# A change to a kernel

A Trainium2 kernel in raw Bass. Each change is traced through the code before it is run; then its result is given, and at the end why.

## The inputs

From the reference program:

~~~python
kernel_name = 'mk_decoder_postln_d4_seqx_r8_d1dc69'
~~~

The reference program's inputs, by name, type and shape:

~~~text
x: float32 [8, 128, 128]
ctx_1024: float32 [8, 128, 128]
mask_Bx1xSxS2_bk1: bool [8, 1, 128, 128]
L0_attn_Wk: float32 [128, 128]
L0_attn_Wv: float32 [128, 128]
L0_attn_Wr: float32 [128, 128]
L0_attn_time_decay: float32 [128]
L0_attn_time_first: float32 [128]
L0_xattn_gamma_media: float32 [128]
L0_xattn_beta_media: float32 [128]
L0_xattn_gamma_lat: float32 [128]
L0_xattn_beta_lat: float32 [128]
L0_xattn_Wq: float32 [128, 1024]
L0_xattn_bq: float32 [1024]
L0_xattn_Wkv: float32 [128, 2048]
L0_xattn_bkv: float32 [2048]
L0_xattn_Wo: float32 [1024, 128]
L0_xattn_bo: float32 [128]
L0_ffn_router_w: float32 [8, 128]
L0_ffn_w13: float32 [8, 128, 512]
L0_ffn_w2: float32 [8, 256, 128]
L1_attn_rot_w: float32 [3, 128]
L1_attn_scale: float32 [1]
L1_attn_bias: float32 []
L1_xattn_Wq: float32 [128, 128]
L1_xattn_bq: float32 [128]
L1_xattn_Wk: float32 [128, 128]
L1_xattn_bk: float32 [128]
L1_xattn_Wv: float32 [128, 128]
L1_xattn_bv: float32 [128]
L1_xattn_Wo: float32 [128, 128]
L1_xattn_bo: float32 [128]
L1_ffn_w_gate: float32 [384, 128]
L1_ffn_w_up: float32 [384, 128]
L1_ffn_w_down: float32 [128, 384]
L2_attn_mix_k: float32 [1, 1, 128]
L2_attn_mix_v: float32 [1, 1, 128]
L2_attn_mix_r: float32 [1, 1, 128]
L2_attn_W_key: float32 [128, 128]
L2_attn_W_value: float32 [128, 128]
L2_attn_W_receptance: float32 [128, 128]
L2_attn_W_output: float32 [128, 128]
L2_attn_time_decay: float32 [16]
L2_attn_time_first: float32 [16]
L2_xattn_wq: float32 [128, 128]
L2_xattn_bq: float32 [128]
L2_xattn_wk: float32 [128, 128]
L2_xattn_bk: float32 [128]
L2_xattn_wv: float32 [128, 128]
L2_xattn_bv: float32 [128]
L2_xattn_wo: float32 [128, 128]
L2_xattn_bo: float32 [128]
L2_ffn_ln1_w: float32 [128]
L2_ffn_ln2_w: float32 [128]
L2_ffn_wq: float32 [128, 128]
L2_ffn_wk: float32 [128, 64]
L2_ffn_wv: float32 [128, 64]
L2_ffn_wo: float32 [128, 128]
L2_ffn_router_w: float32 [128, 8]
L2_ffn_w_gate: float32 [8, 128, 448]
L2_ffn_w_up: float32 [8, 128, 448]
L2_ffn_w_down: float32 [8, 448, 128]
L3_attn_A_log: float32 [64]
L3_attn_WB: float32 [64, 128]
L3_attn_WC: float32 [128, 64]
L3_attn_D: float32 [128]
L3_attn_Wg: float32 [64, 128]
L3_attn_bg: float32 [64]
L3_attn_Wout: float32 [128, 128]
L3_attn_bout: float32 [128]
L3_attn_gamma: float32 [128]
L3_attn_beta: float32 [128]
L3_ffn_router_w: float32 [160, 128]
L3_ffn_expert_bias: float32 [160]
L3_ffn_w_gate: float32 [160, 64, 128]
L3_ffn_w_down: float32 [160, 128, 64]
L3_ffn_w_gate_shared: float32 [64, 128]
L3_ffn_w_down_shared: float32 [128, 64]
~~~

## The kernel

This version passes the check below. Parts that the changes do not touch are left out, as marked.

~~~python
from contextlib import ExitStack
import concourse.bass as bass
from concourse import mybir
F32 = mybir.dt.float32
F32R = mybir.dt.float32r
BF16 = mybir.dt.bfloat16
U8 = mybir.dt.uint8
ALU = mybir.AluOpType
ACT = mybir.ActivationFunctionType
AX = mybir.AxisListType
P = 128
B = 8
T = B * P
HALF = T // 2
HB = B // 2
NH, HD = 16, 8
VA = HD + 1
XH = 8
E = 8
# ... lines 20 to 25 left out
QMAX = 32767.0
# ... lines 27 to 52 left out
PIECES = ["x0_wq", "m0_router", "headmask", "l2_mk", "f2_ln1", None]
PIECE_ENDS = [PACK_AT[n][0] if n else PACK_COLS for n in PIECES]
# ... lines 55 to 60 stand in the diff
PARTS_COLS = 4 * RING + 6 * T + 4 * HALF
def program(nc, xT_in, ctxT_in, ctx_in, mask_in, pack_in, sel8_in, sel160_in, caus_in, identb_in,
            m0_up_in, m0_down_in, m2_up_in, m2_down_in, m3_in, out):
    ctx = ExitStack()
    with ctx:
        def sb(name, shape, dt=F32):
            return ctx.enter_context(nc.sbuf_tensor(name, shape, dt))
        sems = {}
        def S(name):
            if name not in sems:
                sems[name] = ctx.enter_context(nc.semaphore(name))
            return sems[name]
        ps = ctx.enter_context(nc.psum_tensor("ps", [P, 8, 512], F32))
        pack = sb("pack", [P, PACK_COLS])
        def W(name, lo=0, n=None):
            at, cols = PACK_AT[name]
            return pack[:, at + lo:at + (cols if n is None else lo + n)]
        xT = sb("xT", [P, T])
        ctxT = sb("ctxT", [P, T])
        ctx_tm = sb("ctx_tm", [P, T])
# ... lines 81 to 86 left out
        hsum = sb("hsum", [P, T])
        sq = sb("sq", [P, T])
        rstd = sb("rstd", [P, T])
        small = sb("small", [P, 64])
# ... lines 91 to 96 stand in the diff
            parts = overlaid.enter_context(nc.sbuf_tensor("parts", [P, PARTS_COLS], F32R))
        arena = sb("arena", [P, ARENA])
        def A(lo, *shape):
            n = 1
            for s in shape:
                n *= s
            v = arena[:, lo:lo + n]
            if len(shape) == 2:
                v = v.rearrange("p (a b) -> p a b", a=shape[0])
            elif len(shape) == 3:
                v = v.rearrange("p (a b c) -> p a b c", a=shape[0], b=shape[1])
            elif len(shape) == 4:
                v = v.rearrange("p (a b c d) -> p a b c d", a=shape[0], b=shape[1], c=shape[2])
            return v
        def half(buf, p):
            return buf[:, p * HALF:(p + 1) * HALF]
        def bank(n):
            return ps[:, n, :]
        ident = W("ident")
        def linked(eng, name):
            count = [0]
            def link(ins):
                count[0] += 1
                ins.then_inc(S(name), 1)
                eng.wait_ge(S(name), count[0])
            return link
        def piece(eng, name):
            n = next(i for i, e in enumerate(PIECE_ENDS) if PACK_AT[name][0] < e)
            eng.wait_ge(S(f"pack_{n}"), 16)
        block = ctx.enter_context(nc.Block())
        NORMS = ["ctx", "0", "lat", "1", "2", "3", "4", "5", "6", "7", "rms1", "rms2", "8", "inner", "9", "10", "11"]
        def nth(tag, p):
            return 2 * NORMS.index(tag) + p + 1
        def wait_x(eng, l, p=1):
            if l == 0:
                eng.wait_ge(S("x_loaded"), 16)
            else:
                eng.wait_ge(S("x_ready"), 2 * (l - 1) + p + 1)
        def norm_deviations(pe, src, ready, d_bank=2):
            for p in range(2):
                ready(p)
                nc.tensor.matmul(bank(d_bank + p), W("center"), half(src, p), start=True, stop=True).then_inc(S("norm_d"), 1)
        def norm_tensor(pe, tag, src, ready):
            norm_deviations(pe, src, ready)
            norm_mean(pe, tag)
        def norm_mean(pe, tag, var_bank=4):
            for p in range(2):
                pe.wait_ge(S("norm_sq"), nth(tag, p))
# ... lines 145 to 156 stand in the diff
                    nc.scalar.activation(half(rstd, p), bank(var_bank + p), ACT.Sqrt, bias=eps5).then_inc(S("norm_root"), 1)
                log_tables()
            for p in range(2):
                if root:
                    act.wait_ge(S("norm_root"), p + 1)
                else:
                    act.wait_ge(S("norm_var"), nth(tag, p))
                nc.scalar.activation(half(rstd, p), half(rstd, p) if root else bank(var_bank + p), ACT.Ln,
                                     bias=0.0 if root else eps5 if eps is None else eps).then_inc(S("norm_ln"), 1)
# ... lines 166 to 188 stand in the diff
        x_m = A(12288, XH, P)
        x_u = A(13312, XH, P)
        x_c = A(14336, XH)
        x_qs = A(14400, 2, XH, P)
        x_kvts = A(16960, 2, 2, P)
        x_p = A(17472, 2, 4, 2 * P)
        x_pt = A(19520, 2, 2, 512)
# ... lines 196 to 202 stand in the diff
        a_v = A(18432, B, NH, VA)
        a_vflat = A(18432, B * NH * VA)
# ... lines 205 to 209 left out
        a_oT = a_q
# ... lines 211 to 254 left out
        q_w = A(25024, 36, 32)
        q_wT = A(26176, 9, P)
# ... lines 257 to 261 left out
        q_up = A(3456, 3 * T)
        q_gate = A(6528, 3 * T)
        q_sig = A(9600, 3 * T)
        q_col = small[:, 24:29]
        q_s = small[:, 32:37]
        q_i = small[:, 40:45]
        ones1 = sb("ones1", [1, P])
        q_top = sb("q_top", [1, 8])
# ... lines 270 to 273 left out
        r_k = A(21632, T)
# ... lines 275 to 280 left out
        r_dec = small[:, 48:49]
        r_u = small[:, 49:50]
        r_e = small[:, 50:51]
# ... lines 284 to 290 stand in the diff
        d_s = A(1024, T)
        d_w = small[:, 52:53]
        d_e = small[:, 53:54]
# ... lines 294 to 307 left out
        def credited(eng, *names):
            for name in names:
                eng.sem_inc(S(name), CREDIT.get(name, 1))
# ... lines 311 to 341 left out
        def narrow_tensor(pe, t, qsrc, rope, mask, wo, done="y_ready"):
# ... lines 343 to 407 left out
            if not rope:
                wait("_q_ready", 2)
            scores(0, 1, 0)
# ... lines 411 to 421 stand in the diff
                for h in heads[p]:
                    scaled(a_kb[:, h, lo:hi], a_k[:, lo:hi], W("headmask")[:, h:h + 1]).then_inc(R(t, f"_kb{p}"), 1)
        def narrow_keys_scalar(act, t, bk):
            for p in range(2):
                waits(act, t)("_kproj", p + 1)
                nc.scalar.activation(half(a_k, p), bank(6 + p), ACT.Identity, bias=bk).then_inc(R(t, "_k_ready"), 1)
# ... lines 428 to 436 left out
        def narrow_scalar(act, t, rope, bv, scale, bq=None, meanwhile=None):
            wait = waits(act, t)
            credited_once(act, t, "_pt")
            if not rope:
                for p in range(2):
                    wait("_qproj", p + 1)
                    if p == 0:
                        for b in range(2):
                            nc.scalar.activation(a_qs[:, b], ps[:, 2, b * P:(b + 1) * P], ACT.Identity, bias=bq).then_inc(R(t, "_slices"), 1)
# ... lines 446 to 486 left out
        def narrow_vector(dve, t, meanwhile=None):
# ... lines 488 to 582 left out
        def route_vector(dve, t, zterm, link):
# ... lines 584 to 609 left out
            for k in range(3):
                part = m_parts[:, :, k:3 * E:3]
# ... lines 612 to 772 left out
        def _(sp):
# ... lines 774 to 788 left out
            sp.dma_start(ctx_tm[:, :], ctx_in).then_inc(S("ctxtm_loaded"), 16)
# ... lines 790 to 801 left out
            for p in range(2):
                sp.wait_ge(S("x_ready"), 2 * (LAYERS - 1) + p + 1)
                sp.dma_start(half(out, p), half(xT, p)).then_inc(S("stored"), 16)
            sp.wait_ge(S("stored"), 32)
        @block.tensor
        def _(pe):
# ... lines 808 to 810 left out
            for p in range(2):
                mm(bank(2 + p), W("l0_wk"), half(xT, p), start=True, stop=True).then_inc(S("l0_mm"), 1)
# ... lines 813 to 821 stand in the diff
            residual_norm_tensor(pe, 0)
            piece(pe, "x0_wq")
            pe.wait_ge(S("norm_out"), 2)
            for h in range(XH):
                ins = mm(ps[:, 6 + h // 4, (h % 4) * P:(h % 4 + 1) * P], W("x0_wq", h * P, P), W("x0_wk", h * P, P),
# ... lines 827 to 836 stand in the diff
            for h in range(XH):
                ins = mm(ps[:, 7, 0:1], W("x0_wo", h * P, P), W("x0_bv", h, 1), start=(h == 0), stop=(h == XH - 1), skip_group_check=True)
            ins.then_inc(S("x0_mw"), 1)
            pe.wait_ge(S("norm_out"), 4)
            pe.wait_ge(S("x0_u"), 2)
# ... lines 842 to 852 left out
            pe.wait_ge(S("x0_q0"), XH)
            pe.wait_ge(S("x0_q1"), XH)
# ... lines 855 to 887 left out
            x_scores(0, 1, 0)
# ... lines 889 to 898 stand in the diff
            pe.wait_ge(S("consts"), 64)
            wait_x(pe, 2)
            route_tensor(pe, "m0", xT)
# ... lines 902 to 906 left out
            for p in range(2):
                mm(bank(p), g_rot[:, 0, :], half(xT, p), start=True, stop=True).then_inc(S("l1_mm"), 1)
                mm(bank(2 + p), g_rot[:, 1, :], half(xT, p), start=True, stop=True).then_inc(S("l1_mm"), 1)
# ... lines 910 to 935 left out
            for p in range(2):
# ... lines 937 to 939 left out
                ins.then_inc(S("y_ready"), 1)
# ... lines 941 to 944 left out
            narrow_tensor(pe, "x1", xT, False, maskb, W("x1_wo"))
# ... lines 946 to 959 stand in the diff
            largest(0)
            pe.wait_ge(S("f1_xq"), 1)
            for k in range(2):
                for c in range(3):
                    for p in range(2):
# ... lines 965 to 976 stand in the diff
            residual_norm_tensor(pe, 5)
            narrow_keys_tensor(pe, "x2")
            piece(pe, "l2_wk")
            for p in range(2):
                for k, (name, src) in enumerate((("l2_wk", r_k), ("l2_wv", r_v), ("l2_wr", r_r))):
                    pe.wait_ge(S("l2_mix"), 3 * p + k + 1)
                    mm(bank(2 * k + p), W(name), half(src, p), start=True, stop=True).then_inc(S("l2_mm"), 1)
                waits(pe, "x2")("_k_ready", p + 1)
                pe.wait_ge(S("l2_ek"), p + 1)
# ... lines 986 to 994 stand in the diff
            narrow_tensor(pe, "x2", xT, False, None, W("x2_wo"))
            residual_norm_tensor(pe, 7)
            norm_mean(pe, "rms1")
            piece(pe, "f2_wq")
# ... lines 999 to 1004 left out
            for p in range(2):
                wait_x(pe, 9, 1)
# ... lines 1007 to 1033 stand in the diff
            for b in range(B):
                ins = mm(ps[:, 2 + b // 3, (b % 3) * NE:(b % 3 + 1) * NE], xT[:, b * P:(b + 1) * P], W("m3_router"),
                         start=True, stop=True, skip_group_check=True)
            ins.then_inc(R("m3", "_logits"), 1)
            for p in range(2):
                mm(ps[0:64, 6 + p, :], W("m3_sgate"), half(xT, p), start=True, stop=True).then_inc(S("m3_shared"), 1)
# ... lines 1040 to 1089 left out
        def _(act):
            A_ = nc.scalar.activation
            act.wait_ge(S("filled"), 4)
            piece(act, "l0_td")
            A_(d_e, W("l0_td"), ACT.Exp).then_inc(S("l0_e"), 1)
            for p in range(2):
                act.wait_ge(S("l0_mm"), 2 * p + 2)
                A_(bank(4 + p), bank(4 + p), ACT.Sigmoid).then_inc(S("l0_sig"), 1)
# ... lines 1098 to 1108 stand in the diff
            for n in range(0, 2 * XH, 2):
                h, p = n % XH, n // XH
                act.wait_ge(S("x0_qmm"), n + 1)
                A_(half(x_q[:, h, :], p), bank(4 + n % 4), ACT.Identity, bias=x_c[:, h:h + 1]).then_inc(S("x0_q0"), 1)
            def x_exps(v, w, first=False):
# ... lines 1114 to 1116 left out
                for i in range(4):
                    A_(x_p[:, v, i, :], ps[:, 2 * v + i // 2, (i % 2) * 256:(i % 2 + 1) * 256], ACT.Exp,
                       bias=x_nm[:, v, i:i + 1], accum_out=x_sum[:, v, i:i + 1]).then_inc(S("x0_p"), 1)
            def x_outputs(b, v, w):
                act.wait_ge(S("x0_weighed"), w + 1)
                A_(x_q[:, 4 * v:4 * v + 4, bass.ds(b * P, P)], bank(6 + v).rearrange("p (h t) -> p h t", h=4),
                   ACT.Copy).then_inc(S("x0_o"), 1)
            def x_body(i, final):
                for k in range(4):
                    w = 4 * i + k
                    act.wait_ge(S("x0_turned"), w + 1)
                    A_(x_pt[:, k % 2, 0, :], bank(4), ACT.Copy).then_inc(S("x0_ptA"), 1)
# ... lines 1129 to 1135 left out
            x_exps(0, 0, True)
            x_exps(1, 1, True)
# ... lines 1138 to 1144 stand in the diff
            act.wait_ge(S("l1_norm"), 1)
            A_(g_n2, g_n, ACT.Ln).then_inc(S("l1_log"), 1)
            act.wait_ge(S("l1_log"), 1)
            A_(g_n, g_n2, ACT.Exp, scale=-0.5).then_inc(S("l1_root"), 1)
# ... lines 1149 to 1151 left out
            for p in range(2):
                act.wait_ge(S("l1_mm"), 3 * p + 1)
                A_(half(g_q, p), bank(p), ACT.Copy).then_inc(S("l1_qv"), 1)
                act.wait_ge(S("l1_mm"), 3 * p + 3)
                A_(g_v[:, HB * p:HB * (p + 1), :], bank(4 + p).rearrange("p (b d) -> p b d", b=HB), ACT.Copy).then_inc(S("l1_qv"), 1)
            narrow_spread_scalar(act, "x1", range(13, NH), range(13, NH))
            for p in range(2):
                act.wait_ge(S("l1_z"), p + 1)
                A_(g_z[:, HB * p:HB * (p + 1), :], g_z[:, HB * p:HB * (p + 1), :], ACT.Exp).then_inc(S("l1_e"), 1)
            for p in range(2):
                act.wait_ge(S("l1_turned"), p + 1)
                A_(g_pt[:, HB * p:HB * (p + 1), :], bank(p).rearrange("p (b d) -> p b d", b=HB), ACT.Copy).then_inc(S("l1_pt"), 1)
            narrow_values_scalar(act, "x1", 4)
            for p in range(2):
                act.wait_ge(S("l1_in"), p + 1)
                A_(g_in[:, HB * p:HB * (p + 1)], g_in[:, HB * p:HB * (p + 1)], ACT.Ln).then_inc(S("l1_log"), 1)
                act.wait_ge(S("l1_log"), p + 2)
                A_(g_in[:, HB * p:HB * (p + 1)], g_in[:, HB * p:HB * (p + 1)], ACT.Exp, scale=-0.5).then_inc(S("l1_root"), 1)
# ... lines 1170 to 1179 stand in the diff
                    A_(dst[:, n * HALF:(n + 1) * HALF], bank(2 + n), ACT.Copy).then_inc(S("f1_up_gate"), 1)
            for c in range(3):
                act.wait_ge(S("f1_gq"), c + 2)
                A_(q_sig[:, c * T:(c + 1) * T], q_gate[:, c * T:(c + 1) * T], ACT.Sigmoid).then_inc(S("f1_sig"), 1)
            for m, (scale, bias) in enumerate(((q_i[:, 2:3], round_up), (1.0, round_down))):
                for c in range(3):
# ... lines 1186 to 1192 stand in the diff
            A_(r_e, W("l2_td"), ACT.Exp).then_inc(S("l2_decay"), 1)
            A_(r_u, W("l2_tf"), ACT.Exp).then_inc(S("l2_decay"), 1)
            act.wait_ge(S("l2_decay"), 2)
            A_(r_dec, r_e, ACT.Exp, scale=-1.0).then_inc(S("l2_decay"), 1)
            for p in range(2):
                act.wait_ge(S("l2_mm"), 3 * p + 1)
                A_(half(r_ek, p), bank(p), ACT.Exp).then_inc(S("l2_ek"), 1)
            for p in range(2):
                act.wait_ge(S("l2_mm"), 3 * p + 3)
                A_(half(r_sig, p), bank(4 + p), ACT.Sigmoid).then_inc(S("l2_sig"), 1)
# ... lines 1203 to 1212 stand in the diff
            narrow_values_scalar(act, "f2", 6)
            narrow_spread_scalar(act, "f2", (), range(5, 10))
            narrow_scalar(act, "f2", True, None, SCALE8, meanwhile=lambda: narrow_spread_scalar(act, "f2", (), range(10, 12)))
# ... lines 1216 to 1220 left out
            norm_scalar(act, "8")
            A_(s_a, W("l3_alog"), ACT.Exp).then_inc(S("l3_a"), 1)
            for p in range(2):
# ... lines 1224 to 1236 stand in the diff
                A_(t_p[:, 3 * k:min(3 * k + 3, B), :], t_p[:, 3 * k:min(3 * k + 3, B), :], ACT.Sigmoid).then_inc(S("m3_prob"), 1)
            for p in range(2):
                act.wait_ge(S("m3_shared"), p + 1)
                A_(half(t_sh, p)[0:64, :], ps[0:64, 6 + p, :], ACT.Silu).then_inc(S("m3_sact"), 1)
            act.wait_ge(S("m3_route"), 4)
            for b in range(HB):
                A_(t_scaled[:, b, :], t_p[:, b, :], ACT.Copy, scale=t_s[:, b:b + 1]).then_inc(S("m3_prob"), 1)
            waits(act, "m3")("_pad", 1)
            for k in range(3):
                for s in range(SETS):
                    act.wait_ge(S("m3_route"), 4 + SETS * k + s + 1)
                    A_(t_parts[:, :, s, k:3 * SETE:3], t_w[:, :, s * SETE:(s + 1) * SETE], ACT.Copy).then_inc(R("m3", "_parts"), 1)
            def m3_silu(n, p):
                waits(act, "m3")("_gate", n + 1)
                A_(t_sg[:, p], bank(2 + p), ACT.Silu).then_inc(R("m3", "_silu"), 1)
# ... lines 1252 to 1267 left out
            norm_scalar(act, "11")
        @block.vector
# ... lines 1270 to 1282 stand in the diff
                dve.wait_ge(S("l0_mm"), 2 * p + 1)
                for b in range(HB * p, HB * (p + 1)):
                    ins = V.tensor_tensor_scan(d_s[:, b * P:(b + 1) * P], d_w.to_broadcast([P, P]),
                                               ps[:, 2 + p, (b % HB) * P:(b % HB + 1) * P], 0.0, ALU.mult, ALU.add)
                    link(ins)
# ... lines 1288 to 1299 stand in the diff
            dve.wait_ge(S("x0_m"), 2)
            for n in range(1, 2 * XH, 2):
                h, p = n % XH, n // XH
                dve.wait_ge(S("x0_qmm"), n + 1)
                V.tensor_scalar(half(x_q[:, h, :], p), bank(4 + n % 4), x_c[:, h:h + 1], None, ALU.add).then_inc(S("x0_q1"), 1)
# ... lines 1305 to 1325 left out
            x_maxima(1, 1)
            x_normalise(0, 0)
# ... lines 1328 to 1334 stand in the diff
                link(V.tensor_tensor(g_n, W("l1_rc"), W("l1_rc"), ALU.mult))
                link(V.tensor_tensor(g_n2, W("l1_rs"), W("l1_rs"), ALU.mult))
                V.tensor_tensor(g_n, g_n, g_n2, ALU.add).then_inc(S("l1_norm"), 1)
# ... lines 1338 to 1351 left out
            for p in range(2):
# ... lines 1353 to 1357 left out
                V.tensor_tensor(z, z, mx.unsqueeze(2).to_broadcast([P, HB, P]), ALU.subtract).then_inc(S("l1_z"), 1)
# ... lines 1359 to 1371 left out
            for p in range(2):
                av = g_av[:, HB * p:HB * (p + 1), :]
                dve.wait_ge(S("l1_root"), p + 2)
# ... lines 1375 to 1381 stand in the diff
                link(V.tensor_reduce(q_ab, wts, AX.X, ALU.max, apply_absolute_value=True))
                link(V.tensor_scalar(q_sc, q_ab, 1.0 / 7.0, 1e-12, ALU.mult, ALU.max))
                link(V.reciprocal(q_inv, q_sc))
                link(V.tensor_tensor(q_w, wts, q_inv.unsqueeze(2).to_broadcast([P, 36, 32]), ALU.mult))
# ... lines 1386 to 1400 stand in the diff
            def steps(n, src):
                link(V.tensor_scalar(src, src, q_i[:, n:n + 1], ROUND, ALU.mult, ALU.add))
            def from_steps(n, dst, src):
                return V.tensor_scalar(dst, src, ROUND, q_s[:, n:n + 1], ALU.subtract, ALU.mult)
            largest(0, xT[:, :]).then_inc(S("f1_col"), 1)
# ... lines 1406 to 1414 left out
            largest(2, q_part[:, 0, :]).then_inc(S("f1_col"), 1)
# ... lines 1416 to 1422 stand in the diff
                from_steps(1, third(q_gate, c), third(q_gate, c)).then_inc(S("f1_gq"), 1)
# ... lines 1424 to 1432 left out
            link(V.scalar_tensor_tensor(out=q_up, in0=q_gate, scalar=ROUND, in1=q_up, op0=ALU.subtract, op1=ALU.mult))
# ... lines 1434 to 1440 stand in the diff
            steps(4, q_up)
            for c in range(3):
                from_steps(4, third(q_up, c), third(q_up, c)).then_inc(S("f1_o"), 1)
            residual_norm_vector(dve, 5)
            piece(dve, "l2_mk")
            for p in range(2):
# ... lines 1447 to 1449 left out
                for name, dst in (("l2_mk", r_k), ("l2_mv", r_v), ("l2_mr", r_r)):
                    V.scalar_tensor_tensor(out=half(dst, p), in0=half(r_diff, p), scalar=W(name), in1=prev,
                                           op0=ALU.mult, op1=ALU.add).then_inc(S("l2_mix"), 1)
            dve.wait_ge(S("l2_decay"), 3)
            dve.wait_ge(S("l2_zero"), 3)
            for p in range(2):
# ... lines 1456 to 1476 left out
                dve.wait_ge(S("l2_sig"), p + 1)
# ... lines 1478 to 1484 stand in the diff
                V.scalar_tensor_tensor(out=half(f_h, p), in0=half(xT, p), scalar=W("f2_ln1"), in1=half(rstd, p),
# ... lines 1486 to 1489 left out
            for p in range(2):
                dve.wait_ge(S("f2_attn"), p + 1)
                V.tensor_tensor(half(f_x2, p), bank(p), half(xT, p), ALU.add).then_inc(S("f2_x2"), 1)
            dve.wait_ge(S("f2_x2"), 2)
            link(V.tensor_tensor(f_res, f_x2, xT[:, :], ALU.add))
            for p in range(2):
                dve.wait_ge(S("norm_rstd"), nth("rms2", p))
# ... lines 1497 to 1502 left out
            for p in range(2):
# ... lines 1504 to 1506 left out
                for b in range(HB * p, HB * (p + 1)):
# ... lines 1508 to 1522 stand in the diff
            for k in range(3):
                b0, b1 = 3 * k, min(3 * k + 3, B)
                V.tensor_tensor(t_p[:, b0:b1, :], ps[:, 2 + k, 0:(b1 - b0) * NE].rearrange("p (b e) -> p b e", e=NE),
                                W("m3_bias").unsqueeze(1).to_broadcast([P, b1 - b0, NE]), ALU.add).then_inc(S("m3_route"), 1)
# ... lines 1527 to 1648 left out
        return np.repeat(w.reshape(P, 8, HD), 2, axis=1).reshape(P, P)
# ... lines 1650 to 1735 left out
        args.append(nc.dram_tensor(name, a.shape, mybir.dt.from_np(a.dtype), kind="ExternalInput").ap())
# ... lines 1737 to 1740 left out
~~~

## The check

Each version is built for the chip and then run in the instruction-level simulator with its race detector on. The run must end, and the outputs must be finite and agree with the reference within bounds. A version can fail by a data race, a semaphore race, a deadlock, NaN or inf, wrong values, a read of memory that it has not written, or a refusal by the build. The simulator fills memory that was never written with NaN and refuses most reads of bytes that still belong to an earlier tile.

## Change 1, to the kernel above

~~~diff
--- before.py
+++ after.py
@@ -55,6 +55,8 @@
 M0_CH, M0_ROWS = 2, 128
 M2_CH, M2_ROWS = 4, 112
 LAYERS = 12
+FOLDED = (0, 1, 4, 5, 6, 7, 9, 10)
+SUMMED = (2, 3, 8, 11)
 RING = 1408
 ARENA = 27792
 PARTS = 9600
@@ -91,6 +93,9 @@
         eps5 = small[:, 0:1]
         eps6 = small[:, 1:2]
         round_up, round_down = small[:, 2:3], small[:, 3:4]
+        raw_bo, bo = small[:, 56:60], small[:, 60:64]
+        wsum = sb("wsum", [P, B])
+        l3_in = sb("l3_in", [P, P])
         ring = sb("ring", [P, 2, RING])
         with ExitStack() as overlaid:
             overlaid.enter_context(nc.sbuf_tensor("below_parts", [P, PARTS], F32))
@@ -145,12 +150,14 @@
                 nc.tensor.matmul(bank(var_bank + p), W("mean"), half(sq, p), start=True, stop=True).then_inc(S("norm_var"), 1)
         def log_tables():
             nc.scalar.preload_act_table_set("natural_log_exp_and_others")
-        def norm_scalar(act, tag, eps=None, src=None, root=False, d_bank=2, var_bank=4):
-            for p in range(2):
-                if src is None:
+        def norm_scalar(act, tag, eps=None, src=None, root=False, d_bank=2, var_bank=4, ready=None, bias=0.0):
+            for p in range(2):
+                if ready is not None:
+                    ready(p)
+                elif src is None:
                     act.wait_ge(S("norm_d"), nd(tag, p))
                 nc.scalar.activation(half(sq, p), bank(d_bank + p) if src is None else half(src, p),
-                                     ACT.Square).then_inc(S("norm_sq"), 1)
+                                     ACT.Square, bias=bias).then_inc(S("norm_sq"), 1)
             if root:
                 for p in range(2):
                     act.wait_ge(S("norm_var"), nth(tag, p))
@@ -166,23 +173,36 @@
                 act.wait_ge(S("norm_ln"), nth(tag, p))
                 nc.scalar.activation(half(rstd, p), half(rstd, p), ACT.Exp, scale=-1.0 if root else -0.5).then_inc(S("norm_rstd"), 1)
         def nd(tag, p):
-            n = NORMS.index(tag)
-            return 2 * (n - sum(NORMS.index(r) < n for r in ("rms1", "rms2"))) + p + 1
+            return 2 * ("ctx", "2", "3", "8", "11").index(tag) + p + 1
+        def folded_norm_scalar(act, l, bias=0.0, root=False):
+            def ready(p):
+                act.wait_ge(S("y_ready"), 2 * l + p + 1)
+            norm_scalar(act, str(l), root=root, d_bank=0, ready=ready, bias=bias)
+        def residual_seed(pe):
+            for p in range(2):
+                nc.tensor.matmul(bank(p), W("center"), half(xT, p), start=True, stop=False, skip_group_check=True)
         def residual_norm_tensor(pe, l):
+            if l in FOLDED:
+                norm_mean(pe, str(l))
+                return
             def ready(p):
-                pe.wait_ge(S("sum_ready"), 2 * l + p + 1)
+                pe.wait_ge(S("sum_ready"), 2 * SUMMED.index(l) + p + 1)
             norm_tensor(pe, str(l), hsum, ready)
         def residual_norm_vector(dve, l, bias=None, res=None, meanwhile=None):
-            for p in range(2):
-                dve.wait_ge(S("y_ready"), 2 * l + p + 1)
-                nc.vector.scalar_tensor_tensor(out=half(hsum, p), in0=bank(p), scalar=0.0 if bias is None else bias,
-                                               in1=half(xT if res is None else res, p),
-                                               op0=ALU.add, op1=ALU.add).then_inc(S("sum_ready"), 1)
+            if l not in FOLDED:
+                for p in range(2):
+                    dve.wait_ge(S("y_ready"), 2 * l + p + 1)
+                    nc.vector.scalar_tensor_tensor(out=half(hsum, p), in0=bank(p), scalar=0.0, in1=half(xT if res is None else res, p),
+                                                   op0=ALU.add, op1=ALU.add).then_inc(S("sum_ready"), 1)
             if meanwhile:
                 meanwhile()
             for p in range(2):
                 dve.wait_ge(S("norm_rstd"), nth(str(l), p))
-                nc.vector.tensor_tensor(half(xT, p), bank(2 + p), half(rstd, p), ALU.mult).then_inc(S("x_ready"), 1)
+                if l in FOLDED:
+                    nc.vector.scalar_tensor_tensor(out=half(xT, p), in0=bank(p), scalar=0.0 if bias is None else bias, in1=half(rstd, p),
+                                                   op0=ALU.add, op1=ALU.mult).then_inc(S("x_ready"), 1)
+                else:
+                    nc.vector.tensor_tensor(half(xT, p), bank(2 + p), half(rstd, p), ALU.mult).then_inc(S("x_ready"), 1)
         x_q = A(0, XH, T)
         x_kv = A(8192, B, 2, P)
         x_kvt = A(10240, B, 2, P)
@@ -196,7 +216,6 @@
         x_nm = A(21568, 2, 4)
         x_sum = A(21576, 2, 4)
         x_rec = A(21584, 2, 4)
-        x_bo = A(21592, 1)
         a_kb = A(0, NH, T)
         a_q = A(16384, T)
         a_k = A(17408, T)
@@ -284,7 +303,6 @@
         s_sig = A(0, T)
         s_u = A(1024, T)
         s_st = A(2048, T)
-        s_h = A(3072, T)
         s_hn = A(4096, T)
         s_a = small[:, 51:52]
         d_r = A(0, T)
@@ -411,11 +429,14 @@
             with pe.Fori(0, B // 2 - 1) as i:
                 body(i, False)
             body(B // 2 - 1, True)
+            if not rope:
+                pe.wait_ge(S("centered"), 4)
+                residual_seed(pe)
             for p in range(2):
                 wait("_oT", p + 1)
                 if p == 0:
                     turn_outputs(1)
-                mm(bank(p), wo, half(a_oT, p), start=True, stop=True).then_inc(S(done), 1)
+                mm(bank(p), wo, half(a_oT, p), start=rope, stop=True, skip_group_check=True).then_inc(S(done), 1)
         def spread_keys(eng, t, heads, scaled):
             for p, (lo, hi) in enumerate(((0, P), (P, T))):
                 waits(eng, t)("_k_ready", p + 1)
@@ -813,9 +834,11 @@
                 mm(bank(4 + p), W("l0_wr"), half(xT, p), start=True, stop=True).then_inc(S("l0_mm"), 1)
             pe.wait_ge(S("ctx_loaded"), 16)
             norm_deviations(pe, ctxT, lambda p: None, d_bank=6)
+            residual_seed(pe)
+            pe.wait_ge(S("centered"), 1)
             for p in range(2):
                 pe.wait_ge(S("l0_gated"), p + 1)
-                mm(bank(p), W("l0_wv"), half(d_s, p), start=True, stop=True).then_inc(S("y_ready"), 1)
+                mm(bank(p), W("l0_wv"), half(d_s, p), start=False, stop=True, skip_group_check=True).then_inc(S("y_ready"), 1)
             norm_mean(pe, "ctx", var_bank=2)
             for p in range(2):
                 pe.wait_ge(S("norm_ln"), p + 1)
@@ -827,10 +850,10 @@
                          start=True, stop=True, skip_group_check=True)
             ins.then_inc(S("x0_mw"), 1)
             for h in range(XH):
-                ins = mm(ps[:, h // 4, (h % 4) * P:(h % 4 + 1) * P], W("x0_wv", h * P, P), W("x0_wo", h * P, P),
+                ins = mm(ps[:, 2 + h // 4, (h % 4) * P:(h % 4 + 1) * P], W("x0_wv", h * P, P), W("x0_wo", h * P, P),
                          start=True, stop=True, skip_group_check=True)
             ins.then_inc(S("x0_mw"), 1)
-            norm_tensor(pe, "lat", xT, lambda p: wait_x(pe, 1, p))
+            norm_mean(pe, "lat")
             pe.wait_ge(S("x0_m"), 1)
             for h in range(XH):
                 ins = mm(ps[:, 6, h:h + 1], W("x0_wk", h * P, P), W("x0_bq", h, 1), start=True, stop=True, skip_group_check=True)
@@ -889,10 +912,12 @@
             with pe.Fori(0, B // 2 - 1) as i:
                 x_body(i, False)
             x_body(B // 2 - 1, True)
+            residual_seed(pe)
+            mm(ps[:, 4, 0:4], W("center"), raw_bo, start=True, stop=True).then_inc(S("bo_mm"), 1)
             pe.wait_ge(S("x0_o"), 2 * B + 2)
             for p in range(2):
                 for h in range(XH):
-                    ins = mm(bank(p), x_u[:, h, :], half(x_q[:, h, :], p), start=(h == 0), stop=(h == XH - 1))
+                    ins = mm(bank(p), x_u[:, h, :], half(x_q[:, h, :], p), start=False, stop=(h == XH - 1), skip_group_check=True)
                 ins.then_inc(S("y_ready"), 1)
             residual_norm_tensor(pe, 1)
             piece(pe, "m0_router")
@@ -946,14 +971,18 @@
             residual_norm_tensor(pe, 4)
             pe.wait_ge(S("f1_wq"), 1)
             for n in range(9):
-                ins = nc.tensor.transpose(ps[:, (6, 7, 1)[n // 4], (n % 4) * P:(n % 4 + 1) * P],
-                                          q_w[:, 4 * n:4 * n + 4, :].rearrange("p a k -> p (a k)"), ident)
+                dst = ps[:, (6, 7, 2)[n // 4], (n % 4) * P:(n % 4 + 1) * P]
+                part = q_w[:, 4 * n:4 * n + 4, :].rearrange("p a k -> p (a k)")
+                if n < 6:
+                    nc.tensor.transpose(dst, part, ident)
+                else:
+                    ins = mm(dst, part, W("center"), start=True, stop=True, skip_group_check=True)
             ins.then_inc(S("f1_wturned"), 1)
             def largest(n):
                 pe.wait_ge(S("f1_col"), n + 1)
-                nc.tensor.transpose(ps[0:1, 0, 0:P], q_col[:, n:n + 1], ident).then_inc(S("f1_colT"), 1)
+                nc.tensor.transpose(ps[0:1, 2 if n else 0, 0:P], q_col[:, n:n + 1], ident).then_inc(S("f1_colT"), 1)
                 pe.wait_ge(S("f1_top"), n + 1)
-                mm(ps[:, 1, 0:1], ones1[:, :], q_top[:, n:n + 1], start=True, stop=True).then_inc(S("f1_topB"), 1)
+                mm(ps[:, 3 if n else 1, 0:1], ones1[:, :], q_top[:, n:n + 1], start=True, stop=True).then_inc(S("f1_topB"), 1)
             pe.wait_ge(S("filled"), 6)
             wait_x(pe, 5)
             pe.wait_ge(S("f1_wT"), 2)
@@ -965,12 +994,13 @@
                         if k:
                             pe.wait_ge(S("f1_up_gate"), 2 * c + p + 1)
                         mm(bank(2 + 2 * c + p), q_wT[:, 3 * (1 - k) + c, :], half(q_x, p), start=True, stop=True).then_inc(S("f1_mm"), 1)
+            residual_seed(pe)
             for n in range(1, 5):
                 largest(n)
             for c in range(3):
                 pe.wait_ge(S("f1_o"), c + 1)
                 for p in range(2):
-                    ins = mm(bank(p), q_wT[:, 6 + c, :], q_up[:, c * T + p * HALF:c * T + (p + 1) * HALF], start=(c == 0), stop=(c == 2),
+                    ins = mm(bank(p), q_wT[:, 6 + c, :], q_up[:, c * T + p * HALF:c * T + (p + 1) * HALF], start=False, stop=(c == 2),
                              skip_group_check=True)
                     if c == 2:
                         ins.then_inc(S("y_ready"), 1)
@@ -986,9 +1016,10 @@
                 mm(bank(6 + p), W("headsum"), half(r_ek, p), start=True, stop=True).then_inc(S("l2_bsum"), 1)
             pe.wait_ge(S("l2_sig"), 2)
             narrow_values_tensor(pe, "x2", ctxT, 4)
+            residual_seed(pe)
             for p in range(2):
                 pe.wait_ge(S("l2_out"), p + 1)
-                mm(bank(p), W("l2_wo"), half(r_k, p), start=True, stop=True).then_inc(S("y_ready"), 1)
+                mm(bank(p), W("l2_wo"), half(r_k, p), start=False, stop=True, skip_group_check=True).then_inc(S("y_ready"), 1)
             waits(pe, "x2")("_v_ready", 1)
             residual_norm_tensor(pe, 6)
             wait_x(pe, 7)
@@ -1007,27 +1038,29 @@
                 mm(ps[0:64, 2 + p, :], W("l3_wg"), half(xT, p), start=True, stop=True).then_inc(S("l3_mm"), 1)
                 mm(ps[0:64, 4 + p, :], W("l3_wb"), half(xT, p), start=True, stop=True).then_inc(S("l3_mm"), 1)
             for p in range(2):
+                mm(bank(6 + p), l3_in[:, :], half(xT, p), start=True, stop=False, skip_group_check=True)
+            residual_seed(pe)
+            for p in range(2):
                 pe.wait_ge(S("l3_state"), 4 * p + 4)
-                mm(bank(6 + p), W("l3_wc")[0:64, :], half(s_st, p)[0:64, :], start=True, stop=True).then_inc(S("l3_ymm"), 1)
-            def inner_ready(p):
-                pe.wait_ge(S("l3_h"), p + 1)
-            norm_tensor(pe, "inner", s_h, inner_ready)
+                mm(bank(6 + p), W("l3_wc")[0:64, :], half(s_st, p)[0:64, :], start=False, stop=True, skip_group_check=True).then_inc(S("l3_ymm"), 1)
+            norm_mean(pe, "inner")
             for p in range(2):
                 pe.wait_ge(S("l3_hn"), p + 1)
-                mm(bank(p), W("l3_wout"), half(s_hn, p), start=True, stop=True).then_inc(S("y_ready"), 1)
+                mm(bank(p), W("l3_wout"), half(s_hn, p), start=False, stop=True, skip_group_check=True).then_inc(S("y_ready"), 1)
             residual_norm_tensor(pe, 9)
-            pe.wait_ge(S("ctxtm_loaded"), 16)
             for p in range(2):
                 wait_x(pe, 10, 1)
                 for b in range(HB * p, HB * (p + 1)):
                     ins = mm(ps[:, 6 + p, (b % HB) * P:(b % HB + 1) * P], ctxT[:, b * P:(b + 1) * P], xT[:, b * P:(b + 1) * P],
                              start=True, stop=True, skip_group_check=True)
                 ins.then_inc(S("e_up"), 1)
+            pe.wait_ge(S("ctx_centered"), 1)
+            residual_seed(pe)
             for p in range(2):
                 pe.wait_ge(S("e_act"), p + 1)
                 for b in range(HB * p, HB * (p + 1)):
                     ins = mm(ps[:, p, (b % HB) * P:(b % HB + 1) * P], ctx_tm[:, b * P:(b + 1) * P], e_a[:, b * P:(b + 1) * P],
-                             start=True, stop=True, skip_group_check=True)
+                             start=False, stop=True, skip_group_check=True)
                 ins.then_inc(S("y_ready"), 1)
             residual_norm_tensor(pe, 10)
             wait_x(pe, 11)
@@ -1098,11 +1131,11 @@
             log_tables()
             norm_scalar(act, "ctx", d_bank=6, var_bank=2)
             act.wait_ge(S("norm_out"), 2)
-            norm_scalar(act, "0", root=True)
+            folded_norm_scalar(act, 0, root=True)
             act.wait_ge(S("x0_mw"), 1)
             A_(x_m.rearrange("p h d -> p (h d)"), ps[:, 6:8, :].rearrange("p a c -> p (a c)"), ACT.Copy,
                scale=P ** -0.5).then_inc(S("x0_m"), 1)
-            norm_scalar(act, "lat")
+            norm_scalar(act, "lat", src=xT, ready=lambda p: wait_x(act, 1, p))
             act.wait_ge(S("x0_mw"), 3)
             A_(x_c, ps[:, 6, 0:XH], ACT.Copy, scale=P ** -0.5).then_inc(S("x0_m"), 1)
             act.wait_ge(S("x0_m"), 2)
@@ -1138,7 +1171,8 @@
             with act.Fori(0, B // 2 - 1) as i:
                 x_body(i, False)
             x_body(B // 2 - 1, True)
-            norm_scalar(act, "1")
+            act.wait_ge(S("bo"), 1)
+            folded_norm_scalar(act, 1, bo[:, 0:1])
             input_high(act, "m0", xT, lambda p: wait_x(act, 2, p))
             route_scalar(act, "m0")
             mix_scalar(act, "m0", M0_CH, M0_ROWS)
@@ -1170,10 +1204,10 @@
             norm_scalar(act, "3")
             piece(act, "x1_bq")
             narrow_scalar(act, "x1", False, W("x1_bv"), SCALE8, W("x1_bq"))
-            norm_scalar(act, "4")
+            folded_norm_scalar(act, 4, bo[:, 1:2])
             act.wait_ge(S("f1_wturned"), 1)
             A_(q_wT[:, 0:8, :].rearrange("p a k -> p (a k)"), ps[:, 6:8, :].rearrange("p a c -> p (a c)"), ACT.Copy).then_inc(S("f1_wT"), 1)
-            A_(q_wT[:, 8, :], ps[:, 1, 0:P], ACT.Copy).then_inc(S("f1_wT"), 1)
+            A_(q_wT[:, 8, :], ps[:, 2, 0:P], ACT.Copy).then_inc(S("f1_wT"), 1)
             for k, dst in enumerate((q_up, q_gate)):
                 for n in range(6):
                     act.wait_ge(S("f1_mm"), 6 * k + n + 1)
@@ -1186,7 +1220,7 @@
                     act.wait_ge(S("f1_up_gate"), 12 + m * (c + 1))
                     A_(q_up[:, c * T:(c + 1) * T], q_up[:, c * T:(c + 1) * T], ACT.Identity, scale=scale, bias=bias).then_inc(S("f1_up_gate"), 1)
             log_tables()
-            norm_scalar(act, "5")
+            folded_norm_scalar(act, 5)
             piece(act, "x2_bk")
             narrow_keys_scalar(act, "x2", W("x2_bk"))
             piece(act, "l2_td")
@@ -1203,10 +1237,10 @@
             log_tables()
             narrow_values_scalar(act, "x2", 4)
             narrow_spread_scalar(act, "x2", range(11, NH), range(11, NH))
-            norm_scalar(act, "6")
+            folded_norm_scalar(act, 6)
             piece(act, "x2_bq")
             narrow_scalar(act, "x2", False, W("x2_bv"), SCALE8, W("x2_bq"))
-            norm_scalar(act, "7")
+            folded_norm_scalar(act, 7, bo[:, 2:3])
             wait_x(act, 8)
             norm_scalar(act, "rms1", eps6, xT)
             narrow_spread_scalar(act, "f2", range(3, 11), ())
@@ -1224,13 +1258,13 @@
                 act.wait_ge(S("l3_mm"), 2 * p + 1)
                 A_(half(s_sig, p)[0:64, :], ps[0:64, 2 + p, :], ACT.Sigmoid, bias=W("l3_bg")[0:64, :]).then_inc(S("l3_sig"), 1)
             log_tables()
-            norm_scalar(act, "inner")
-            norm_scalar(act, "9")
+            norm_scalar(act, "inner", d_bank=6, ready=lambda p: act.wait_ge(S("l3_ymm"), p + 1))
+            folded_norm_scalar(act, 9, bo[:, 3:4])
             for p in range(2):
                 act.wait_ge(S("e_up"), p + 1)
                 A_(half(e_a, p), bank(6 + p), ACT.Gelu_apprx_tanh).then_inc(S("e_act"), 1)
             log_tables()
-            norm_scalar(act, "10")
+            folded_norm_scalar(act, 10)
             input_high(act, "m3", xT, lambda p: wait_x(act, 11, p))
             for k in range(3):
                 act.wait_ge(S("m3_route"), k + 1)
@@ -1270,13 +1304,24 @@
         def _(dve):
             V = nc.vector
             link = linked(dve, "dve_step")
-            def affine_norm(tag, s, g, b, d_bank=2):
+            def affine_norm(tag, s, g, b, src):
                 for p in range(2):
                     dst = x_kv[:, HB * p:HB * (p + 1), s, :]
                     dve.wait_ge(S("norm_rstd"), nth(tag, p))
-                    link(V.tensor_tensor(dst, bank(d_bank + p).rearrange("p (b t) -> p b t", b=HB),
+                    link(V.tensor_tensor(dst, src(p).rearrange("p (b t) -> p b t", b=HB),
                                          half(rstd, p).rearrange("p (b t) -> p b t", b=HB), ALU.mult))
                     V.tensor_scalar(dst, dst, W(g), W(b), ALU.mult, ALU.add).then_inc(S("norm_out"), 1)
+            def center_rows(w, dst):
+                total = wsum[0:w.shape[0], 0:w.shape[1]]
+                link(V.tensor_reduce(total, w, AX.X, ALU.add))
+                return V.scalar_tensor_tensor(out=dst, in0=total.unsqueeze(2).to_broadcast(list(w.shape)), scalar=-1.0 / P, in1=w,
+                                              op0=ALU.mult, op1=ALU.add)
+            def center_weights(w):
+                w = w.rearrange("p (a b) -> p a b", a=1)
+                link(center_rows(w, w))
+            piece(dve, "l0_wv")
+            center_weights(W("l0_wv"))
+            dve.sem_inc(S("centered"), 1)
             dve.wait_ge(S("l0_e"), 1)
             link(V.tensor_scalar(d_w, d_e, -1.0, None, ALU.mult))
             for p in range(2):
@@ -1288,12 +1333,17 @@
                 dve.wait_ge(S("l0_sig"), p + 1)
                 V.tensor_tensor(half(d_s, p), half(d_s, p), bank(4 + p), ALU.mult).then_inc(S("l0_gated"), 1)
             piece(dve, "x0_gm")
-            residual_norm_vector(dve, 0, meanwhile=lambda: affine_norm("ctx", 0, "x0_gm", "x0_bm", d_bank=6))
+            residual_norm_vector(dve, 0, meanwhile=lambda: affine_norm("ctx", 0, "x0_gm", "x0_bm", lambda p: bank(6 + p)))
             dve.wait_ge(S("x0_mw"), 2)
-            V.tensor_copy(x_u.rearrange("p h d -> p (h d)"), ps[:, 0:2, :].rearrange("p a c -> p (a c)")).then_inc(S("x0_u"), 1)
-            affine_norm("lat", 1, "x0_gl", "x0_bl")
+            center_rows(ps[:, 2:4, :].rearrange("p a (c d) -> p (a c) d", d=P), x_u).then_inc(S("x0_u"), 1)
+            affine_norm("lat", 1, "x0_gl", "x0_bl", lambda p: half(xT, p))
             dve.wait_ge(S("x0_mw"), 3)
-            V.tensor_tensor(x_bo, ps[:, 7, 0:1], W("x0_bo"), ALU.add).then_inc(S("x0_u"), 1)
+            piece(dve, "x2_bo")
+            V.tensor_copy(raw_bo[:, 1:2], W("x1_bo"))
+            V.tensor_copy(raw_bo[:, 2:3], W("x2_bo"))
+            piece(dve, "l3_bout")
+            V.tensor_copy(raw_bo[:, 3:4], W("l3_bout"))
+            V.tensor_tensor(raw_bo[:, 0:1], ps[:, 7, 0:1], W("x0_bo"), ALU.add).then_inc(S("x0_u"), 1)
             for n in range(4):
                 dve.wait_ge(S("x0_kvt"), 2 * n + 2)
                 V.tensor_copy(x_kvt[:, 2 * n:2 * n + 2].rearrange("p b s d -> p (b s d)"), bank(n)).then_inc(S("x0_kvt_sb"), 1)
@@ -1328,7 +1378,18 @@
             with dve.Fori(0, B // 2 - 1) as i:
                 x_body(i, False)
             x_body(B // 2 - 1, True)
-            residual_norm_vector(dve, 1, x_bo)
+            dve.wait_ge(S("bo_mm"), 1)
+            V.tensor_copy(bo, ps[:, 4, 0:4]).then_inc(S("bo"), 1)
+            def center_outputs():
+                for name in ("x1_wo", "l2_wo", "x2_wo"):
+                    center_weights(W(name))
+                    dve.sem_inc(S("centered"), 1)
+                center_weights(W("l3_wout"))
+                center_weights(W("l3_wc")[0:64, :])
+                dve.sem_inc(S("centered"), 1)
+                link(V.tensor_scalar(wsum[:, 0:1], W("l3_d"), 1.0, None, ALU.add))
+                V.tensor_scalar(l3_in[:, :], W("center"), wsum[:, 0:1], None, ALU.mult).then_inc(S("centered"), 1)
+            residual_norm_vector(dve, 1, bo[:, 0:1], meanwhile=center_outputs)
             route_vector(dve, "m0", 1e-6, link)
             mix_vector(dve, "m0", xT, M0_CH, M0_ROWS)
             def rotations():
@@ -1375,7 +1436,11 @@
                 V.tensor_tensor(av, av, g_in[:, HB * p:HB * (p + 1)].unsqueeze(2).to_broadcast([P, HB, P]), ALU.mult).then_inc(S("l1_out"), 1)
             dve.wait_ge(S("mask_loaded"), 16)
             V.tensor_scalar(maskb[:, :], mask8[:, :], NEG, None, ALU.mult).then_inc(S("maskb"), 1)
-            residual_norm_vector(dve, 3)
+            def center_context():
+                dve.wait_ge(S("ctxtm_loaded"), 16)
+                ctx_rows = ctx_tm[:, :].rearrange("p (b d) -> p b d", b=B)
+                center_rows(ctx_rows, ctx_rows).then_inc(S("ctx_centered"), 1)
+            residual_norm_vector(dve, 3, meanwhile=center_context)
             def four_bits():
                 at = PACK_AT["f1_gate"][0]
                 wts = pack[:, at:at + 9 * P].rearrange("p (a k) -> p a k", k=32)
@@ -1386,15 +1451,15 @@
                 link(V.tensor_scalar(q_w, q_w, ROUND, ROUND, ALU.add, ALU.subtract))
                 V.tensor_tensor(q_w, q_w, q_sc.unsqueeze(2).to_broadcast([P, 36, 32]), ALU.mult).then_inc(S("f1_wq"), 1)
             narrow_vector(dve, "x1", four_bits)
-            residual_norm_vector(dve, 4, W("x1_bo"))
+            residual_norm_vector(dve, 4, bo[:, 1:2])
             wait_x(dve, 5)
             def over_partitions(n):
                 dve.wait_ge(S("f1_colT"), n + 1)
-                V.tensor_reduce(q_top[:, n:n + 1], ps[0:1, 0, 0:P], AX.X, ALU.max).then_inc(S("f1_top"), 1)
+                V.tensor_reduce(q_top[:, n:n + 1], ps[0:1, 2 if n else 0, 0:P], AX.X, ALU.max).then_inc(S("f1_top"), 1)
                 dve.wait_ge(S("f1_topB"), n + 1)
             def quantum(n):
                 over_partitions(n)
-                link(V.tensor_scalar(q_s[:, n:n + 1], ps[:, 1, 0:1], 1.0 / QMAX, 1e-12, ALU.mult, ALU.max))
+                link(V.tensor_scalar(q_s[:, n:n + 1], ps[:, 3 if n else 1, 0:1], 1.0 / QMAX, 1e-12, ALU.mult, ALU.max))
                 link(V.reciprocal(q_i[:, n:n + 1], q_s[:, n:n + 1]))
             def largest(n, src):
                 return V.tensor_reduce(q_col[:, n:n + 1], src, AX.X, ALU.max, apply_absolute_value=True)
@@ -1416,7 +1481,7 @@
             quantum(1)
             steps(1, q_gate)
             over_partitions(2)
-            link(V.tensor_scalar(q_s[:, 2:3], ps[:, 1, 0:1], 1.0 / QMAX, 1e-12, ALU.mult, ALU.max))
+            link(V.tensor_scalar(q_s[:, 2:3], ps[:, 3, 0:1], 1.0 / QMAX, 1e-12, ALU.mult, ALU.max))
             V.reciprocal(q_i[:, 2:3], q_s[:, 2:3]).then_inc(S("f1_gq"), 1)
             third = lambda buf, c: buf[:, c * T:(c + 1) * T]
             for c in range(3):
@@ -1434,7 +1499,7 @@
             largest(4, q_up).then_inc(S("f1_col"), 1)
             over_partitions(4)
             link(V.tensor_tensor(q_s[:, 3:4], q_s[:, 3:4], q_s[:, 2:3], ALU.mult))
-            link(V.tensor_scalar(q_s[:, 4:5], ps[:, 1, 0:1], q_s[:, 3:4], 1.0 / QMAX, ALU.mult, ALU.mult))
+            link(V.tensor_scalar(q_s[:, 4:5], ps[:, 3, 0:1], q_s[:, 3:4], 1.0 / QMAX, ALU.mult, ALU.mult))
             link(V.tensor_scalar(q_s[:, 4:5], q_s[:, 4:5], 1e-12, None, ALU.max))
             link(V.reciprocal(q_i[:, 4:5], q_s[:, 4:5]))
             link(V.tensor_tensor(q_i[:, 4:5], q_i[:, 4:5], q_s[:, 3:4], ALU.mult))
@@ -1478,7 +1543,7 @@
                 V.tensor_tensor(half(r_k, p), half(r_den, p), half(r_sig, p), ALU.mult).then_inc(S("l2_out"), 1)
             residual_norm_vector(dve, 6)
             narrow_vector(dve, "x2")
-            residual_norm_vector(dve, 7, W("x2_bo"))
+            residual_norm_vector(dve, 7, bo[:, 2:3])
             piece(dve, "f2_ln1")
             for p in range(2):
                 dve.wait_ge(S("norm_rstd"), nth("rms1", p))
@@ -1508,15 +1573,10 @@
                     V.tensor_tensor_scan(s_st[0:64, b * P:(b + 1) * P], s_a[0:64, :].to_broadcast([64, P]),
                                          s_u[0:64, b * P:(b + 1) * P], 0.0, ALU.mult, ALU.add).then_inc(S("l3_state"), 1)
             for p in range(2):
-                dve.wait_ge(S("l3_ymm"), p + 1)
-                link(V.scalar_tensor_tensor(out=half(s_h, p), in0=half(xT, p), scalar=W("l3_d"), in1=bank(6 + p),
-                                            op0=ALU.mult, op1=ALU.add))
-                V.tensor_tensor(half(s_h, p), half(s_h, p), half(xT, p), ALU.add).then_inc(S("l3_h"), 1)
-            for p in range(2):
                 dve.wait_ge(S("norm_rstd"), nth("inner", p))
-                link(V.tensor_tensor(half(s_hn, p), bank(2 + p), half(rstd, p), ALU.mult))
+                link(V.tensor_tensor(half(s_hn, p), bank(6 + p), half(rstd, p), ALU.mult))
                 V.tensor_scalar(half(s_hn, p), half(s_hn, p), W("l3_gamma"), W("l3_beta"), ALU.mult, ALU.add).then_inc(S("l3_hn"), 1)
-            residual_norm_vector(dve, 9, W("l3_bout"))
+            residual_norm_vector(dve, 9, bo[:, 3:4])
             residual_norm_vector(dve, 10)
             input_low(dve, V, "m3", xT)
             waits(dve, "m3")("_logits", 1)
~~~

### Trace

1. Hunks in order.
- Constants: FOLDED and SUMMED.
- Buffers: `raw_bo`, `bo` in `small[:, 56:64]`, new `wsum` [128,8] and `l3_in` [128,128].
- `norm_scalar`: gains `ready` and `bias`. `nd` is renumbered. `folded_norm_scalar` and `residual_seed` (banks 0, 1) are new. Residual norms split by FOLDED.
- `x_bo` and `s_h` go.
- `narrow_tensor`: wait `centered` 4, seed, accumulate `wo`.
- PE: layer 0 seed with `centered` 1; x0 `wv·wo` moves to banks 2, 3; "lat" keeps only its mean; layer 1 seed and `bo_mm` in bank 4; f1 uses banks 2, 3; seeds for l2, l3, e.
- ACT: matching norm calls, wait `bo`, bank 2 for `q_wT[:, 8]`.
- DVE: `center_rows`, `center_weights`, bias copies, `center_outputs`, `center_context`, f1 banks, inner norm from bank 6.

2. Semaphore counts. `norm_d` is now raised only for ctx, 2, 3, 8, 11, two each. `nd` gives 1–2, 3–4, 5–6, 7–8, 9–10, which fits. `sum_ready` for layers 2, 3, 8, 11 is waited at 1–2, 3–4, 5–6, 7–8, and DVE raises it only for those. `norm_sq`, `norm_var` and `norm_rstd` still follow NORMS on ACT. These counts close.

3. Layer 0. Banks 2, 3 hold wk, 4, 5 wr, 6, 7 the ctx deviations, so a seed in 0, 1 meets no reader. PE waits `centered` 1, and DVE raises it with `sem_inc` after `link(center_rows(w, w))` has waited for completion. `l0_wv` has its own `piece(dve, "l0_wv")`. The matmul with `start=False` adds to bits set by the seed. ACT squares bank p after `y_ready`; DVE reads it after `norm_rstd`, so the reads do not meet. Closed.

4. x0 prelude. Do `wv·wo` results in banks 2, 3 overwrite the ctx variance too early? PE waits `norm_ln` 1 and 2 first, after ACT's Ln reads. DVE reads them after `x0_mw` 2. In `center_rows` only `in1` is in PSUM, the other input being `wsum`; this meets the PSUM rule of the Trainium skill. `p (a c) d` merges strides 512 and 128. For "lat", ACT waits `x_ready` p+1 and squares xT, already zero-mean; `affine_norm` multiplies the same xT. Closed.

5. `raw_bo`. Four DVE writes occur, the last raising `x0_u` to 2. PE waits `x0_u` 2 before its `raw_bo` read. The skill calls DVE's queue strict FIFO, and the writes are disjoint columns. The other question is who brings in their sources. The lines are `piece(dve, "x2_bo")`, `V.tensor_copy(raw_bo[:, 1:2], W("x1_bo"))`, `V.tensor_copy(raw_bo[:, 2:3], W("x2_bo"))`, then `piece(dve, "l3_bout")`.

6. `piece` finds the first end above the name's column and waits on that one semaphore, `pack_n`. Ends lie at the starts of x0_wq, m0_router, headmask, l2_mk, f2_ln1 and at the end of the pack. Following the layers (x1 is layer 4, f1 5, l2 6, x2 7, f2 8, l3 9), x1's parameters would fall in piece 3 (headmask up to l2_mk), l2 and x2 in piece 4, l3 in piece 5. The layout table is left out, so this placement is inferred from names.

7. On that placement DVE has waited `pack_0` (l0_wv), `pack_1` (x0_gm), `pack_4` and `pack_5`, not `pack_3`. Could another engine carry the order? DVE's last waits are `x0_mw` 3 and the norms; PE has by then called `piece(pe, "x0_wq")`, and ACT `piece(act, "l0_td")`. ACT's `piece(act, "x1_bq")` comes only after norm 3. Before the change the first DVE read of `x1_bo` was in layer 4, after that wait. The new read moves ahead of it.

8. Does a later piece's completion imply piece 3? The skill on DMA states that completion is not FIFO per issuing engine, and only the full count says that a DMA's data has landed. The SP lines that issue the pieces are left out; a wait there between pieces could order them, but none is visible.

9. `center_outputs` repeats the exposure: its first trip is `center_weights(W("x1_wo"))`, which reduces and rewrites x1_wo in place. It runs after `bo_mm`, again with no wait on piece 3. An unordered DMA into the same bytes is a write against both read and write. The other trips, l2_wo and x2_wo, rest on the x2_bo piece, and l3 names on the l3_bout piece.

10. If instead x2 lay with x1 in piece 3, l2_wo, from l2_mk onward, would more likely be in piece 4 and lack the wait. One layout that closes everything needs x1, l2 and x2 all in one waited piece; nothing printed supports it.

11. Layer 1 banks. The seed goes to 0, 1 after the final `x_body`, whose turned probabilities need the Exp reads finished. Bank 4's bias result is copied by DVE, raising `bo`; ACT waits `bo` before squaring, and the variance matmul into bank 4 waits `norm_sq`. Closed.

12. Narrow seeds precede `wait("_oT", p + 1)` and `turn_outputs(1)`. The banks of `turn_outputs` are left out, so a clash there cannot be settled.

13. f1. Transposes 0–3 use bank 6, 4–7 bank 7, 8 bank 2. n = 6, 7, 8 are `part.T @ center`, which centers the output axis. `largest(0)` writes banks 0, 1 after `wait_x(pe, 5)`; `largest(1..4)` uses 2, 3, after gate copies, since `f1_col` 2 needs q_gate. The seed follows `f1_xq`. Closed.

14. l3: only wg (2, 3) and wb (4, 5) precede, so seeds in 0, 1 and 6, 7 are free. Removing `s_h` removes the paired `l3_h` wait; ACT waits `l3_ymm` instead. `l3_in` scales rows of center by 1 + d, giving centered (1 + d)x. PE's `wait_x` in later layers covers its DVE write. The context centering waits `ctxtm_loaded`, and PE waits `ctx_centered`. Closed. Growth is 544 bytes; no sum can be formed.

15. Weighing: arithmetic, counts and visible banks hold. The early reads of x1_bo and x1_wo have no visible wait on their own piece, and that is met in layer 1 ahead of anything else. The unseen pack layout and SP queue leave room for a pass. A data race on pack is the likeliest forecast.

Verdict before the run: it fails with a data race (chance of passing: 42 in 100).

### Result

The version passed the check. It also gave the right result on a Trainium2 chip.

## Why change 1 passed

A near version failed with a data race:

~~~text
PsumBankConflict: PSUM bank conflict (core 0): DVE READ(ps) and the earlier PE WRITE(ps) both use PSUM bank 0, partitions 0-31, and nothing orders them: the earlier instruction is PE instruction #26 and engine DVE is only synchronized with PE instructions through #14.
Prior Instruction I-223 :  PE Matmult out=[dt.float32@ps_set+384:[[4096, 128], [1, 128]]] in=[dt.float32@pack_set+4225:[[9811, 128], [1, 128]], dt.float32@pack_set+3201:[[9811, 128], [1, 128]]] start_tensor_calc=True stop_tensor_calc=True tile_size=(128, 128) tile_position=(0, 0) 
[cut]
~~~

From that version to this one:

~~~diff
--- before.py
+++ after.py
@@ -851,5 +851,5 @@
             ins.then_inc(S("x0_mw"), 1)
             for h in range(XH):
-                ins = mm(ps[:, h // 4, (h % 4) * P:(h % 4 + 1) * P], W("x0_wv", h * P, P), W("x0_wo", h * P, P),
+                ins = mm(ps[:, 2 + h // 4, (h % 4) * P:(h % 4 + 1) * P], W("x0_wv", h * P, P), W("x0_wo", h * P, P),
                          start=True, stop=True, skip_group_check=True)
             ins.then_inc(S("x0_mw"), 1)
@@ -1336,5 +1336,5 @@
             residual_norm_vector(dve, 0, meanwhile=lambda: affine_norm("ctx", 0, "x0_gm", "x0_bm", lambda p: bank(6 + p)))
             dve.wait_ge(S("x0_mw"), 2)
-            center_rows(ps[:, 0:2, :].rearrange("p a (c d) -> p (a c) d", d=P), x_u).then_inc(S("x0_u"), 1)
+            center_rows(ps[:, 2:4, :].rearrange("p a (c d) -> p (a c) d", d=P), x_u).then_inc(S("x0_u"), 1)
             affine_norm("lat", 1, "x0_gl", "x0_bl", lambda p: half(xT, p))
             dve.wait_ge(S("x0_mw"), 3)
~~~

The tightest place is layer 0's folded residual. Its output stays in banks 0 and 1 until DVE runs `in0=bank(p)` with `half(rstd, p)`, which raises `x_ready`. Before that, PE issues the `x0_wv`·`x0_wo` products, with `pe.wait_ge(S("norm_out"), 2)` as its last wait on DVE. That count is raised by `affine_norm("ctx", ...)` inside `meanwhile`, ahead of the `x_ready` reads, so it orders nothing against them.

`ps[:, 2 + h // 4, ...]` keeps the products out of banks 0 and 1. Banks 2 and 3 held the ctx variance, which PE has waited out through `norm_ln`. The next printed use of banks 0 and 1 follows `norm_out` 4, which DVE reaches after both `x_ready` reads.

The near version wrote `ps[:, h // 4, ...]`. Its message names a Matmult at `ps_set+384`, which is bank 0 for h = 3, PE #26, with DVE synchronized only through #14. The message does not print the DVE instruction, but a read after DVE's wait on `x0_mw` 2 would be synchronized past #26, and the only printed DVE read of bank 0 before that wait is the folded one.

The original kernel was safe in banks 0 and 1 because PE waited `sum_ready`, raised by the DVE read. The rule is the message's, and the Trainium skill's PSUM page agrees: accesses by two engines to one bank and quadrant must be ordered.

The trace in hindsight. Steps 7, 8 and 9 made the forecast wrong. Step 6 placed `x1_bo` and `x1_wo` in piece 3 and x2 in piece 4 from layer names, and steps 7 to 9 then treated `V.tensor_copy(raw_bo[:, 1:2], W("x1_bo"))` as unordered. Step 10 admitted that another layout would close it, so the printed lines never showed a race. The run reports none; which unseen order covers x1 is not established.

Step 4 tested the new banks 2 and 3 but never asked why the products left banks 0 and 1. Setting `norm_out` 2 beside the `meanwhile` call before the `x_ready` loop, and noting that FOLDED layers lose `sum_ready`, would have found that risk and its closing line.

Step 5 closed the four `raw_bo` writes on "strict FIFO". The Trainium skill gives that as queue order.

To carry over. When a fold leaves a result in PSUM until a later DVE read, check that each later PE write to that bank waits for an increment raised after that read, and not for one raised earlier in DVE's program.
